# A change to a kernel

A Trainium2 kernel in raw Bass for eight cores. Each change is traced through the code before it is run; then its result is given, and at the end why.

## The inputs

From the reference program:

~~~python
kernel_name = 'mk_seq_postln_d1_jaxref_1024_9de2cf'
def setup_inputs(seed: int = 0):
    np.random.seed(seed)
    _w = jnp.asarray
    def _L0_attn_setup():
        import jax, jax.numpy as jnp
        import numpy as np
        INF = 1000000000.0
        D = 1024
        key = jax.random.key(seed)
        k_enc, k_r = jax.random.split(key)
        encoding = jax.random.normal(k_enc, (8, 2048, D), dtype=jnp.float32)
        R = jax.random.normal(k_r, (D, D), dtype=jnp.float32) / D
        return {'encoding': encoding, 'R': R}
    _L0_attn_in = _L0_attn_setup()
    def _L0_ffn_setup():
        import jax, jax.numpy as jnp
        import numpy as np
        QB = 127.0
        EPS = 1e-05
        def _ste(x, q):
            return x + jax.lax.stop_gradient(q - x)
        def bitlinear(x, W, b):
            w_scale = jnp.clip(jnp.mean(jnp.abs(W)), EPS, None)
            Wq = _ste(W, jnp.clip(jnp.round(W / w_scale), -1.0, 1.0) * w_scale)
            x_scale = jnp.clip(jnp.max(jnp.abs(x), axis=-1, keepdims=True), EPS, None)
            xq = _ste(x, jnp.clip(jnp.round(x * (QB / x_scale)), -QB - 1.0, QB) * (x_scale / QB))
            return jnp.einsum('bnd,hd->bnh', xq, Wq) + b
        key = jax.random.key(seed)
        k0, k1, k2 = jax.random.split(key, 3)
        B, N, D = (8, 4096, 1024)
        H = int(D * 4.0)
        x = jax.random.normal(k0, (B, N, D), dtype=jnp.float32)
        W1 = jax.random.normal(k1, (H, D), dtype=jnp.float32) * 0.02
        b1 = jnp.zeros((H,), dtype=jnp.float32)
        W2 = jax.random.normal(k2, (D, H), dtype=jnp.float32) * 0.02
        b2 = jnp.zeros((D,), dtype=jnp.float32)
        return {'x': x, 'W1': W1, 'b1': b1, 'W2': W2, 'b2': b2}
    _L0_ffn_in = _L0_ffn_setup()
    _d = {
        "L0_attn_encoding": _L0_attn_in["encoding"],
        "L0_attn_R": _L0_attn_in["R"],
        "L0_ffn_W1": _L0_ffn_in["W1"],
        "L0_ffn_b1": _L0_ffn_in["b1"],
        "L0_ffn_W2": _L0_ffn_in["W2"],
        "L0_ffn_b2": _L0_ffn_in["b2"],
    }
    _x0 = _d["L0_attn_encoding"]
    _d["L0_attn_encoding"] = jax.random.normal(jax.random.fold_in(jax.random.key(seed), 1), (8, 4096, 1024), dtype=_x0.dtype)
    del _x0
    return _d
~~~

## The kernel

This version passes the check below. Parts that the changes do not touch are left out, as marked.

~~~python
import numpy as np
import ml_dtypes
import contextlib
import concourse.bass as bass
import concourse.mybir as mybir
from concourse.bass_utils import run_bass_kernel_spmd
F32 = mybir.dt.float32
BF16 = mybir.dt.bfloat16
F16 = mybir.dt.float16
F8 = mybir.dt.float8e4
AF = mybir.ActivationFunctionType
ALU = mybir.AluOpType
AXX = mybir.AxisListType.X
RH = 1536.0
EPS = 1e-5
QB = 127.0
NEG = -1e9
NT = 32
T = NT * 128
D = 1024
H = 4096
NG = NT // 4
# ... lines 23 to 31 stand in the diff
    def __init__(self, sem):
        self.sem = sem
        self.n = 0
    def up(self):
        self.n += 1
        return self.sem
class Ring:
    def __init__(self):
        self.index = {}
        self.slot = {}
        self.prev = {}
        self.nth = {}
        self.latest = {}
        self.uses = {}
    def add(self, key, slot):
        self.index[key] = len(self.index)
        self.slot[key] = slot
        self.prev[key] = self.latest.get(slot)
        self.nth[key] = self.uses.get(slot, 0)
        self.latest[slot] = key
        self.uses[slot] = self.nth[key] + 1
def nsup_of(o):
    return (ORDER[o] + 4) // 4
def width_of(o, s):
    return min(512, 128 * (ORDER[o] + 1) - 512 * s)
def blocks_of(o):
    ns = nsup_of(o)
# ... lines 59 to 70 stand in the diff
        if o >= first:
            full = sum(tile_work(k) for k in range(first, last + 1))
# ... lines 73 to 81 stand in the diff
    enc = nc.dram_tensor("enc", [T, D], F32, kind="ExternalInput")
    r_mat = nc.dram_tensor("r_mat", [D, D], F32, kind="ExternalInput")
    w1t = nc.dram_tensor("w1t", [D, H], F32, kind="ExternalInput")
    w2t = nc.dram_tensor("w2t", [H, D], F32, kind="ExternalInput")
    b1r_i = nc.dram_tensor("b1r_i", [128, 1024], F32, kind="ExternalInput")
    b2r_i = nc.dram_tensor("b2r_i", [128, 512], F32, kind="ExternalInput")
    maski = nc.dram_tensor("maski", [128, 128], BF16, kind="ExternalInput")
    identi = nc.dram_tensor("identi", [128, 128], BF16, kind="ExternalInput")
    enct0 = nc.dram_tensor("enct0", [D, 512], F32, kind="ExternalInput")
    ones_i = nc.dram_tensor("ones_i", [128, 2], F32, kind="ExternalInput")
    out = nc.dram_tensor("out", [T, D], F32, kind="ExternalOutput")
    y1pre_h = nc.dram_tensor("y1pre_h", [T, D], F32, kind="Internal")
    w1q_h = nc.dram_tensor("w1q_h", [D, H // 2], BF16, kind="Internal")
    w2q_h = nc.dram_tensor("w2q_h", [H, D // 2], BF16, kind="Internal")
    with stack:
        def sbuf(name, shape, dt):
            return stack.enter_context(nc.sbuf_tensor(name, shape, dt))
        def sem(name):
            return stack.enter_context(nc.semaphore(name))
        big = sbuf("big", [128, 65536], BF16)
        med = sbuf("med", [128, 39424], BF16)
        junk = sbuf("junk", [128, 1024], F8)
# ... lines 104 to 110 stand in the diff
        s_encld = [sem(f"s_encld{j}") for j in range(8)]
        s_tr = [sem(f"s_tr{j}") for j in range(4)]
        s_rld = [sem(f"s_rld{j}") for j in range(8)]
# ... lines 114 to 122 stand in the diff
        s_nmax = sem("s_nmax")
# ... lines 124 to 132 stand in the diff
        s_dve = sem("s_dve")
        s_nhalf = sem("s_nhalf")
        s_brow = sem("s_brow")
        s_bias = sem("s_bias")
# ... lines 137 to 142 stand in the diff
        s_f = sem("s_f")
        s_g = sem("s_g")
        s_hq = sem("s_hq")
# ... lines 146 to 149 left out
        s_epiB = sem("s_epiB")
        s_rstdB = sem("s_rstdB")
        s_out = sem("s_out")
        s_outst = [sem(f"s_outst{j}") for j in range(NY)]
        block = stack.enter_context(nc.Block())
        def etm(k):
            return big[:, 1024 * k:1024 * (k + 1)]
        efm_all = big[:, 32768:65536].rearrange("p (c n) -> p c n", c=8)
        def efm(c, lo, hi):
            return big[:, 32768 + 4096 * c + lo:32768 + 4096 * c + hi]
        def Rsb(d):
            return med[:, 1024 * d:1024 * (d + 1)]
        def encR(e):
            return med[:, 8192 + 512 * e:8192 + 512 * (e + 1)]
        def A_sb(sl):
            return med[:, 12288 + 512 * sl:12288 + 512 * (sl + 1)]
        def AT_sb(sl):
# ... lines 167 to 178 stand in the diff
            return w8pairs(sl).bitcast(F8)
        def rstage(d):
            return big[:, 8192 + 2048 * d:8192 + 2048 * (d + 1)].bitcast(F32)
        def e0stage(c):
            return big[:, 24576 + 1024 * c:24576 + 1024 * (c + 1)].bitcast(F32)
        w1all = big[:, 16384:32768].bitcast(F8)
        def w1tb(d):
            return w1all[:, 4096 * d:4096 * (d + 1)]
        def w1pairs(d):
            return big[:, 16384 + 2048 * d:16384 + 2048 * (d + 1)]
        def w2pairs(c):
            return big[:, 32768 + 4096 * c + 2048:32768 + 4096 * (c + 1)]
        def w2tb(h):
            return w2pairs(h // 4).bitcast(F8)[:, 1024 * (h % 4):1024 * (h % 4 + 1)]
        hbig = big[:, 0:8192].bitcast(F32)
        hq_tm = big[:, 8192:12416]
        hq_half = hq_tm.bitcast(F16)
        def hq_fm(sl):
            return med[:, 8192 + 4224 * sl:8192 + 4224 * (sl + 1)]
        xq_tm = med[:, 0:1152]
        xf0 = med[:, 1152:2304]
        xscr = med[:, 2304:3328].bitcast(F16)
        b1r = med[:, 3328:4352]
        b2r = med[:, 4352:4864]
        b2st = med[:, 4864:5888].bitcast(F32)
        b1st = med[:, 5888:7936].bitcast(F32)
        xf1 = med[:, 16640:17792]
        sqB = med[:, 17792:18816]
# ... lines 207 to 217 stand in the diff
                col[name] = (sum(x[1] for x in col.values()), w)
            lo, w = col[name]
            return stats[:, lo:lo + w]
        sums = [st("sums0", 8), st("sums1", 8)]
# ... lines 222 to 234 stand in the diff
        wsi = [st("w1si"), st("w2si")]
        wpt = [st("w1pt"), st("w2pt")]
        wnt = [st("w1nt"), st("w2nt")]
        nmrA = st("nmrA")
# ... lines 239 to 253 left out
        uB = st("uB", 2)
        rstdB = st("rstdB", 2)
# ... lines 256 to 260 left out
        ps = Ring()
        freed = {}
        su = Ring()
        ar = Ring()
        at = Ring()
        n_cp = 0
        for o in range(NT):
            ns = nsup_of(o)
            for s in blocks_of(o):
# ... lines 270 to 276 stand in the diff
            for key in fills:
                ps.add(key, len(ps.index) % NB)
                if key[0] == "S" and key[2] >= ns - 2:
                    freed[key] = (s_exp, ar.index[o, key[2]] + 1)
                else:
                    n_cp += 1
                    freed[key] = (s_cp, n_cp)
# ... lines 284 to 292 stand in the diff
        pf = Ring()
        for i in range(NT):
            for sup in range(8):
                pf.add((i, sup), (8 * i + sup) % NB)
        def w_src(n):
            if n < 32:
                r, q = divmod(n, 4)
                return w1t[128 * r:128 * (r + 1), 1024 * q:1024 * (q + 1)]
            return w2t[128 * (n - 32):128 * (n - 31), :]
        def w_dst(n):
            if n < 32:
                r, q = divmod(n, 4)
                return w1q_h[128 * r:128 * (r + 1), 512 * q:512 * (q + 1)]
            return w2q_h[128 * (n - 32):128 * (n - 31), :]
        def sync_prog(q):
# ... lines 308 to 312 left out
            def xq_transp(i):
                q.wait_ge(s_xq, i + 1)
                if i >= 2:
                    q.wait_ge(s_f, pf.index[i - 2, 7] + 1)
                q.dma_start_transpose(xq_fm(i % 2).rearrange("p (b r) -> p b r", r=128),
                                      xq_tm).then_inc(s_xT, 16)
# ... lines 319 to 324 left out
            for o in range(NT + 1):
                if o < NT:
                    for s in blocks_of(o):
                        n = width_of(o, s)
                        q.wait_ge(s_exp, ar.index[o, s] + 1)
                        if at.prev[o, s] is not None:
                            q.wait_ge(s_avc, at.index[at.prev[o, s]] + 1)
                        q.dma_start_transpose(
                            AT_sb(at.slot[o, s])[:, 0:n].rearrange("p (b r) -> p b r", r=128),
                            A_sb(ar.slot[o, s])[:, 0:n]).then_inc(s_at[at.slot[o, s]], 16)
                while done < T_UPTO[o]:
# ... lines 336 to 346 stand in the diff
                        q.wait_ge(*av_done[NT - 1])
                    xq_transp(i + 1)
                for k in range(4):
# ... lines 350 to 352 left out
                    lo, hi = 8 * k, 8 * k + (9 if k == 3 else 8)
                    q.dma_start_transpose(
                        hq_fm(i % 2)[:, 128 * lo:128 * hi].rearrange("p (b r) -> p b r", r=128),
                        hq_tm[:, 128 * lo:128 * hi]).then_inc(s_hT[k], 16)
        def gpsimd_prog(q):
            seen = {"enc": 0, "ld": 0, "st": 0}
            def enc_loads(upto):
                while seen["enc"] < min(upto, NT):
                    k = seen["enc"]
                    if k >= 8:
                        q.wait_ge(s_encld[k % 8], 16 * (k // 8))
                    if k == 8:
# ... lines 365 to 428 stand in the diff
            for c in range(8):
# ... lines 430 to 465 stand in the diff
                if d % 2:
                    q.wait_ge(s_rld[d], 16)
                    q.copy(Rsb(d), rstage(d)).then_inc(s_rca, 1)
                else:
                    q.wait_ge(s_e0ld[d], 16)
                    q.copy(efm(d, 0, 512), e0stage(d)).then_inc(s_rca, 1)
            for o in range(NT + 1):
                if o < NT:
# ... lines 474 to 480 stand in the diff
                        if p is not None:
                            q.wait_ge(s_at[at.slot[p]], 16 * (at.nth[p] + 1))
# ... lines 483 to 503 stand in the diff
                        q.wait_ge(s_f, pf.index[i, sup] + 1)
                        if sup == 0 and i == 0:
                            q.wait_ge(*av_done[NT - 1])
                        if sup == 0 and i >= 1:
                            q.wait_ge(s_hq, 4 * i)
                        q.activation(hbig[:, 512 * sup:512 * (sup + 1)], bank[pf.slot[i, sup]][:, :], AF.Gelu,
                                     scale=s1c[:, i % 2:i % 2 + 1]).then_inc(s_g, 1)
                    if sup == 1 and i >= 2:
                        q.wait_ge(s_y2, i - 1)
                        if i >= 3:
# ... lines 514 to 529 stand in the diff
                    v.tensor_scalar(w8(j % 3), sl, wnt[w], None, ALU.is_lt, saturate=False).then_inc(own.up(), 1)
                    v.wait_ge(own.sem, own.n)
                    v.scalar_tensor_tensor(w8(j % 3), sl, wpt[w], w8(j % 3), ALU.is_gt,
                                           ALU.subtract, saturate=False).then_inc(s_wq, 1)
            def scale(w):
                v.wait_ge(s_ps, ps.index["W", w] + 1)
                v.tensor_scalar(wsb[w], bank[ps.slot["W", w]][:, 0:1], 1.0 / (D * H), EPS, ALU.mult,
                                ALU.max).then_inc(s_cp, 1)
                v.wait_ge(s_cp, freed["W", w][1])
                v.reciprocal(wsi[w], wsb[w]).then_inc(own.up(), 1)
                v.tensor_scalar(wpt[w], wsb[w], 0.5, None, ALU.mult).then_inc(own.up(), 1)
                v.tensor_scalar(wnt[w], wsb[w], -0.5, None, ALU.mult).then_inc(own.up(), 1)
            def encR_out(m):
                for e in range(8):
                    v.wait_ge(s_ps, ps.index["E", m, e] + 1)
                    v.tensor_copy(encR(e), bank[ps.slot["E", m, e]][:, :]).then_inc(s_cp, 1)
            def scores_out(o):
                ns = nsup_of(o)
                n, last = w_due(o - 1), w_due(o)
                for s in range(ns):
                    b = bank[ps.slot["S", o, s]]
                    v.wait_ge(s_ps, ps.index["S", o, s] + 1)
                    if s == 0 and o >= 1:
                        v.wait_ge(s_nmax, o)
                    if s < ns - 2:
                        if su.prev[o, s] is not None:
                            v.wait_ge(s_exp, ar.index[su.prev[o, s]] + 1)
                        v.tensor_scalar(S_sb(su.slot[o, s]), b[:, :], 1.0, None, ALU.mult, ALU.max,
                                        accum_out=bmax[:, s:s + 1]).then_inc(s_cp, 1)
                    else:
                        v.reduce_max(bmax[:, s:s + 1], b[:, 0:width_of(o, s)], axis=AXX).then_inc(own.up(), 1)
# ... lines 561 to 569 stand in the diff
                if o >= 2:
                    v.wait_ge(*exp_done[o - 2])
# ... lines 572 to 599 stand in the diff
                v.tensor_copy(b2r, b2st).then_inc(own.up(), 1)
                v.wait_ge(own.sem, own.n)
                v.scalar_tensor_tensor(b1r, b1r, ones_sb[:, 1:2], b1st, ALU.mult, ALU.add).then_inc(s_bias, 1)
# ... lines 603 to 613 stand in the diff
                v.tensor_scalar(xs1, xmx, EPS, 1.0 / QB, ALU.max, ALU.mult).then_inc(own.up(), 1)
                v.wait_ge(own.sem, own.n)
                v.reciprocal(cx, xs1).then_inc(own.up(), 1)
            def xprep_b(i):
                y = y1t(i % NY)
                v.wait_ge(own.sem, own.n)
                v.tensor_scalar(xscr, y, cx, RH, ALU.mult, ALU.add).then_inc(own.up(), 1)
                raw = own.n
                v.tensor_scalar(t1, cx, wsi[0], None, ALU.mult).then_inc(own.up(), 1)
                if i >= 2:
                    v.wait_ge(s_g, pf.index[i - 2, 7] + 1)
                v.tensor_scalar(s1c[:, i % 2:i % 2 + 1], xs1, wsb[0], None, ALU.mult)
# ... lines 626 to 628 left out
                v.tensor_scalar(xq_tm[:, 0:1024], xscr, RH, None, ALU.subtract)
                v.wait_ge(own.sem, own.n)
                hi, lo = hi_cols(xq_tm[:, 1024:1152]), lo_cols(xq_tm[:, 1024:1152])
                t4 = t1.unsqueeze(2).broadcast_to((128, 4, 2))
                v.tensor_copy(hi, t4).then_inc(own.up(), 1)
                v.wait_ge(own.sem, own.n)
                v.tensor_tensor(lo, t4, hi, ALU.subtract).then_inc(s_xq, 1)
            def red(i, sup):
                v.wait_ge(s_g, pf.index[i, sup] + 1)
                v.reduce_max(habs[:, sup:sup + 1], hbig[:, 512 * sup:512 * (sup + 1)], axis=AXX,
                             apply_absolute_value=True).then_inc(own.up(), 1)
            def quant_h(i):
                def scale(k):
                    if i >= 1:
                        v.wait_ge(s_hT[k], 16 * i)
                    v.tensor_scalar(hq_half[:, 1024 * k:1024 * (k + 1)], hbig[:, 1024 * k:1024 * (k + 1)],
                                    ch, RH, ALU.mult, ALU.add).then_inc(own.up(), 1)
# ... lines 646 to 650 left out
                hi, lo = hi_cols(hq_tm[:, 4096:4224]), lo_cols(hq_tm[:, 4096:4224])
                t4 = t2h.unsqueeze(2).broadcast_to((128, 4, 2))
                v.wait_ge(own.sem, own.n)
                v.reduce_max(hmx, habs, axis=AXX).then_inc(own.up(), 1)
                v.wait_ge(own.sem, own.n)
                v.tensor_scalar(xs2, hmx, EPS, 1.0 / QB, ALU.max, ALU.mult).then_inc(own.up(), 1)
                v.wait_ge(own.sem, own.n)
                v.reciprocal(ch, xs2).then_inc(own.up(), 1)
# ... lines 659 to 665 left out
                v.tensor_scalar(t2h, ch, wsi[1], None, ALU.mult).then_inc(own.up(), 1)
# ... lines 667 to 670 left out
                v.tensor_copy(hi, t4).then_inc(own.up(), 1)
# ... lines 672 to 674 left out
                v.tensor_tensor(lo, t4, hi, ALU.subtract).then_inc(s_hq, 1)
            def epi_a(i):
                y = y1t(i % NY)
                v.wait_ge(s_mm2, i + 1)
                v.scalar_tensor_tensor(y, pav[:, :], s2c[:, i % 2:i % 2 + 1], y, ALU.mult,
                                       ALU.add, accum_out=rowsB).then_inc(s_y2, 1)
                v.wait_ge(s_y2, i + 1)
                v.tensor_scalar(nmB[:, i % 2:i % 2 + 1], rowsB, -1.0 / 1024.0, None,
                                ALU.mult).then_inc(own.up(), 1)
            def epi_b(i):
                v.wait_ge(s_sqB, i + 1)
                v.wait_ge(own.sem, own.n)
                v.scalar_tensor_tensor(u2, rowsB, nmB[:, i % 2:i % 2 + 1], ssqB, ALU.mult,
                                       ALU.add).then_inc(own.up(), 1)
                v.wait_ge(own.sem, own.n)
                v.tensor_scalar(uB[:, i % 2:i % 2 + 1], u2, 1.0 / 1024.0, EPS, ALU.mult,
                                ALU.add).then_inc(s_epiB, 1)
            def final(i):
                y = y1t(i % NY)
                v.wait_ge(s_rstdB, i + 1)
                r = rstdB[:, i % 2:i % 2 + 1]
                v.tensor_tensor(nmrB, nmB[:, i % 2:i % 2 + 1], r, ALU.mult).then_inc(own.up(), 1)
                v.wait_ge(own.sem, own.n)
                v.tensor_scalar(y, y, r, nmrB, ALU.mult, ALU.add).then_inc(s_out, 1)
            v.memset(nhalf, -0.5).then_inc(s_nhalf, 1)
# ... lines 700 to 705 left out
                    v.tensor_copy(Rsb(d), rstage(d)).then_inc(s_rcv, 1)
            v.wait_ge(s_const, 48)
            encR_out(0)
# ... lines 709 to 738 stand in the diff
                if i >= 2:
                    epi_a(i - 2)
                if i < NT:
                    red(i, 0)
# ... lines 743 to 748 stand in the diff
                    red(i, 2)
                if i + 1 < NT:
                    xprep_b(i + 1)
# ... lines 752 to 757 stand in the diff
                    red(i, 5)
                    red(i, 6)
                    red(i, 7)
                    quant_h(i)
        def tensor_prog(t):
            def bank_free(key):
                if ps.prev[key] is not None:
                    by, n = freed[ps.prev[key]]
                    t.wait_ge(by, n)
            def enc_R_first():
                for e0, e1 in ((0, NB), (NB, 8)):
                    for d in range(8):
# ... lines 770 to 772 left out
                        for e in range(e0, e1):
                            if d == 0:
                                bank_free(("E", 0, e))
                            mm = t.matmul(bank[ps.slot["E", 0, e]][:, :], Rsb(d)[:, 128 * e:128 * (e + 1)],
# ... lines 777 to 790 left out
            def scores(o):
                qi, ns = ORDER[o], nsup_of(o)
# ... lines 793 to 805 left out
            def av(o):
                nb = ORDER[o] + 1
                if o >= 1:
                    t.wait_ge(s_avfree, o)
                todo = [(s, bb) for s in blocks_of(o) for bb in range(4 * s, min(4 * s + 4, nb))]
                for n, (s, bb) in enumerate(todo):
                    sl = at.slot[o, s]
                    if bb % 4 == 0:
                        t.wait_ge(s_at[sl], 16 * (at.nth[o, s] + 1))
# ... lines 815 to 817 left out
                    for hf in range(2):
                        mm = t.matmul(pav[:, 512 * hf:512 * (hf + 1)],
                                      AT_sb(sl)[:, 128 * (bb % 4):128 * (bb % 4 + 1)],
                                      etm(bb)[:, 512 * hf:512 * (hf + 1)], start=(n == 0),
                                      stop=(n == len(todo) - 1))
                        if hf == 1 and (n == len(todo) - 1 or todo[n + 1][0] != s):
                            mm.then_inc(s_avc, 1)
            def scale_sum(w):
                bank_free(("W", w))
                t.wait_ge(s_csum, w + 1)
                t.matmul(bank[ps.slot["W", w]][:, 0:1], csum[:, w:w + 1].broadcast_to((128, 128)),
                         ones_sb[:, 0:1], start=True, stop=True).then_inc(s_ps, 1)
            enc_R_first()
# ... lines 831 to 837 stand in the diff
                    if o % 4 == 3 and o + 1 < NT:
                        enc_R(o // 4 + 1)
                if o >= 1:
                    av(o - 1)
            def mm1(i):
                xf = xq_fm(i % 2)
                t.wait_ge(s_xT, 16 * (i + 1))
                for half in range(2):
                    if pf.prev[i, 4 * half + 3] is not None:
                        t.wait_ge(s_g, pf.index[pf.prev[i, 4 * half + 3]] + 1)
                    for g in range(4):
                        t.matmul(bank[pf.slot[i, 4 * half + g]][:, :], xf[32 * g:32 * g + 4, 1024:1152],
                                 b1r[32 * g:32 * g + 4, 512 * half:512 * (half + 1)], start=True, stop=False,
                                 tile_position=(32 * g, 0))
                    for g in range(4):
                        sup = 4 * half + g
                        for d in range(8):
                            if i == 0 and sup == 0:
# ... lines 856 to 878 left out
            t.wait_ge(s_avfree, NT)
# ... lines 880 to 928 left out
~~~

## The check

Each version is built for the chip and then run in the instruction-level simulator with its race detector on. The run must end, and the outputs must be finite and agree with the reference within bounds. A version can fail by a data race, a semaphore race, a deadlock, NaN or inf, wrong values, a read of memory that it has not written, or a refusal by the build. The simulator fills memory that was never written with NaN and refuses most reads of bytes that still belong to an earlier tile. The race detector takes semaphore waits and drains, with what follows from them, as order. Queue order serves between TensorE's matmuls and transposes, except in the row-tile case below; on another engine it does not order a compute instruction's write after an earlier compute instruction's read, whatever the distance. It also counts as data races, when nothing orders them, two engines on one PSUM bank and 32-partition quadrant, reads included; two matmuls from different row tiles of one tiling mode into one bank and quadrant; and two Pool instructions in which different Q7 cores both read or both write the same 16 partitions, the cores being counted from each operand's start partition. A wait on an engine's compute instruction covers its earlier compute instructions. Most reads of SBUF or PSUM bytes last written under another tensor's name are refused, padding included.

## Change 1, to the kernel above

~~~diff
--- before.py
+++ after.py
@@ -23,9 +23,8 @@
 MSTREAM = [0, 1, 2, 4, 5, 6, 7, 3]
 ORDER = [4 * m + j for m in MSTREAM for j in range(4)]
 LASTG = NT - 4
-NY = 8
+NY = 6
 NB = 6
-NL = 128
 NA = 6
 NS = 6
 class Tally:
@@ -59,12 +58,63 @@
     return list(range(max(ns - 2, 0), ns)) + list(range(max(ns - 2, 0)))
 def tile_work(o):
     return 4 * (ORDER[o] + 1) + (64 if o % 4 == 3 else 0)
-W_STEPS = [("sum", n) for n in range(32)]
-for _n in range(32):
-    W_STEPS += [("quant", _n), ("sum", 32 + _n)]
-W_STEPS += [("quant", 32 + _n) for _n in range(32)]
-W_PHASES = [(2, 12, 0, 32), (14, 20, 32, 96), (22, 26, 96, 128)]
-W_SLOT = [n % 5 if n < 32 else n % 3 for n in range(NL)]
+class Chunk:
+    def __init__(self, chunk, slot):
+        self.chunk = chunk
+        self.slot = slot
+        self.readers = []
+        self.nth = 0
+def weight_plan():
+    loads, steps = [], []
+    count = {"sum": 0, "quant": 0}
+    def load(chunk, slot):
+        loads.append(Chunk(chunk, slot))
+        return loads[-1]
+    def step(kind, c):
+        c.readers.append((kind, count[kind], len(steps)))
+        steps.append((kind, count[kind], c))
+        count[kind] += 1
+    rows = []
+    for n in range(32):
+        rows.append(load(n, n % 6))
+        step("sum", rows[-1])
+    stay = {c.slot: c for c in rows[26:]}
+    todo = list(range(26))
+    for slot in (4, 5):
+        step("quant", stay[slot])
+    sums = list(range(32, 64))
+    k = 0
+    for slot in range(4):
+        step("quant", stay[slot])
+        step("sum", load(sums.pop(0), slot))
+    while todo:
+        step("quant", load(todo.pop(0), k % 4))
+        k += 1
+        if len(sums) > 4:
+            step("sum", load(sums.pop(0), k % 4))
+            k += 1
+    rows = []
+    while sums:
+        rows.append(load(sums.pop(0), k % 4))
+        step("sum", rows[-1])
+        k += 1
+    for c in rows:
+        step("quant", c)
+    for n in range(32, 60):
+        step("quant", load(n, k % 4))
+        k += 1
+    return loads, steps
+W_LOADS, W_STEPS = weight_plan()
+W_QCHUNK = [c.chunk for kind, _, c in W_STEPS if kind == "quant"]
+W_PREV = []
+_last = {}
+for _c in W_LOADS:
+    W_PREV.append(_last.get(_c.slot, [None])[-1])
+    _last.setdefault(_c.slot, []).append(_c)
+    _c.nth = len(_last[_c.slot])
+W_MIXED = 32 + 64
+W_PHASES = [(4, 13, 0, 32), (15, 20, 32, W_MIXED), (22, 26, W_MIXED, 128)]
+SCALE_AT = (15, 22)
 def w_due(o):
     due = 0
     for first, last, lo, hi in W_PHASES:
@@ -73,9 +123,7 @@
             done = sum(tile_work(k) for k in range(first, min(o, last) + 1))
             due = lo + int(round((hi - lo) * done / full))
     return due
-def w_index(kind, n):
-    return [x[1] for x in W_STEPS if x[0] == kind].index(n)
-T_UPTO = [6, 8, 9, 10, 11, 12, 14, 16, 18, 20, 21] + [min(22 + o, NT) for o in range(22)]
+T_UPTO = [4, 4, 6, 8, 9, 10, 12, 12, 15, 18, 20, 20, 21, 22, 24, 24, 25, 26, 28, 28, 29, 30] + [NT] * 11
 def build_nc():
     stack = contextlib.ExitStack()
     nc = bass.Bass("TRN2", target_bir_lowering=False)
@@ -104,7 +152,7 @@
         mask_sb = sbuf("mask_sb", [128, 128], BF16)
         ident = sbuf("ident", [128, 128], BF16)
         ones_sb = sbuf("ones_sb", [128, 2], F32)
-        stats = sbuf("stats", [128, 272], F32)
+        stats = sbuf("stats", [128, 192], F32)
         bank = [stack.enter_context(nc.psum_tensor(f"bank{i}", [128, 512], F32)) for i in range(NB)]
         pav = stack.enter_context(nc.psum_tensor("pav", [128, 1024], F32))
         s_const = sem("s_const")
@@ -114,9 +162,8 @@
         s_e0ld = [sem(f"s_e0ld{j}") for j in range(8)]
         s_rcv = sem("s_rcv")
         s_rca = sem("s_rca")
-        s_eres = [sem(f"s_eres{j}") for j in range(3)]
-        s_y1st = [sem(f"s_y1st{j}") for j in range(3)]
-        s_wld = [sem(f"s_wld{j}") for j in range(5)]
+        s_ost = [sem(f"s_ost{j}") for j in range(2)]
+        s_wld = [sem(f"s_wld{j}") for j in range(6)]
         s_wst = [sem(f"s_wst{j}") for j in range(3)]
         s_ps = sem("s_ps")
         s_cp = sem("s_cp")
@@ -124,9 +171,8 @@
         s_exp = sem("s_exp")
         s_at = [sem(f"s_at{j}") for j in range(8)]
         s_avc = sem("s_avc")
+        s_rcp = sem("s_rcp")
         s_avfree = sem("s_avfree")
-        s_sqA = sem("s_sqA")
-        s_epiA = sem("s_epiA")
         s_wabs = sem("s_wabs")
         s_csum = sem("s_csum")
         s_wq = sem("s_wq")
@@ -137,6 +183,10 @@
         s_w1 = [sem(f"s_w1_{j}") for j in range(8)]
         s_w2 = [sem(f"s_w2_{j}") for j in range(8)]
         s_y1ld = [sem(f"s_y1ld{j}") for j in range(NY)]
+        s_xin = [sem(f"s_xin{j}") for j in range(3)]
+        s_ysum = sem("s_ysum")
+        s_sqA = sem("s_sqA")
+        s_epiA = sem("s_epiA")
         s_rstdA = sem("s_rstdA")
         s_xq = sem("s_xq")
         s_xT = sem("s_xT")
@@ -167,12 +217,12 @@
             return med[:, 15360 + 512 * sl:15360 + 512 * (sl + 1)]
         def S_sb(sl):
             return med[:, 19456 + 1024 * sl:19456 + 1024 * (sl + 1)].bitcast(F32)
-        def eres(sl):
+        def ost(sl):
             return med[:, 25600 + 2048 * sl:25600 + 2048 * (sl + 1)].bitcast(F32)
         def wslot(sl):
-            if sl < 3:
-                return med[:, 31744 + 2048 * sl:31744 + 2048 * (sl + 1)].bitcast(F32)
-            return big[:, 28672 + 2048 * (sl - 3):28672 + 2048 * (sl - 2)].bitcast(F32)
+            if sl < 4:
+                return med[:, 29696 + 2048 * sl:29696 + 2048 * (sl + 1)].bitcast(F32)
+            return big[:, 28672 + 2048 * (sl - 4):28672 + 2048 * (sl - 3)].bitcast(F32)
         def w8pairs(sl):
             return med[:, 37888 + 512 * sl:37888 + 512 * (sl + 1)]
         def w8(sl):
@@ -207,11 +257,13 @@
         def xq_fm(sl):
             return xf1 if sl else xf0
         def y1t(sl):
-            if sl < 3:
+            if sl < 2:
                 return wslot(sl)
-            if sl < 6:
-                return eres(sl - 3)
-            return med[:, 19456 + 2048 * (sl - 6):19456 + 2048 * (sl - 5)].bitcast(F32)
+            if sl < 5:
+                return med[:, 19456 + 2048 * (sl - 2):19456 + 2048 * (sl - 1)].bitcast(F32)
+            return ost(0)
+        def xin(sl):
+            return wslot(2 + sl) if sl < 2 else ost(1)
         col = {}
         def st(name, w=1):
             if name not in col:
@@ -222,13 +274,14 @@
         bmax = st("bmax", 8)
         nmax = st("nmax", 2)
         rcp = st("rcp", 2)
-        rows = st("rows")
+        t2 = st("t2")
+        nhalf = st("nhalf")
+        rows = st("rows", 2)
         msq = st("msq")
-        t2 = st("t2")
-        nmA = st("nmA", NT)
-        uA = st("uA", NT)
-        rstdA = st("rstdA", NT)
-        nhalf = st("nhalf", LASTG)
+        nmA = st("nmA", 4)
+        uA = st("uA", 2)
+        tA = st("tA")
+        rstdA = st("rstdA", 4)
         colab = [st("colab", 32), st("colab2", 32)]
         csum = st("csum", 2)
         wsb = [st("w1sb"), st("w2sb")]
@@ -270,7 +323,7 @@
                 ar.add((o, s), len(ar.index) % NA)
                 at.add((o, s), len(at.index) % 8)
             fills = [("E", 0, e) for e in range(8)] if o == 0 else []
-            fills += [("W", w) for w in range(2) if o == (14, 22)[w]]
+            fills += [("W", w) for w in range(2) if o == SCALE_AT[w]]
             fills += [("S", o, s) for s in range(ns)]
             if o % 4 == 3 and o + 1 < NT:
                 fills += [("E", o // 4 + 1, e) for e in range(8)]
@@ -284,9 +337,6 @@
             for s in range(ns - 2):
                 su.add((o, s), len(su.index) % NS)
         n_exp = len(ar.index)
-        wr = Ring()
-        for n in range(NL):
-            wr.add(n, W_SLOT[n])
         av_done = [(s_avc, ar.index[o, blocks_of(o)[-1]] + 1) for o in range(NT)]
         exp_done = [(s_exp, ar.index[o, blocks_of(o)[-1]] + 1) for o in range(NT)]
         wst_all = [22, 21, 21]
@@ -336,11 +386,10 @@
                     enc_transp(done)
                     done += 1
                 if o >= 1:
-                    qi, j = ORDER[o - 1], (o - 1) % 3
+                    qi, j = ORDER[o - 1], (o - 1) % 2
                     q.wait_ge(s_avfree, o)
-                    q.dma_start(y1pre_h[128 * qi:128 * (qi + 1), :], eres(j)).then_inc(s_y1st[j], 16)
-                if o == NT - 1:
-                    xq_transp(0)
+                    q.dma_start(y1pre_h[128 * qi:128 * (qi + 1), :], ost(j)).then_inc(s_ost[j], 16)
+            xq_transp(0)
             for i in range(NT):
                 if i + 1 < NT:
                     if i == 0:
@@ -365,64 +414,58 @@
                         q.wait_ge(s_rcv, 8)
                         q.wait_ge(s_rca, 8)
                     if k == 28:
-                        q.wait_ge(s_wabs, 32)
+                        w_stores(2)
                     q.dma_start(etm(k), enc[128 * k:128 * (k + 1), :]).then_inc(s_encld[k % 8], 16)
                     seen["enc"] += 1
-            def eres_load(o):
-                q.dma_start(eres(o % 3), enc[128 * ORDER[o]:128 * (ORDER[o] + 1), :]).then_inc(
-                    s_eres[o % 3], 16)
             def w_stores(upto):
                 while seen["st"] < upto:
                     j = seen["st"]
                     q.wait_ge(s_wq, j + 1)
-                    q.dma_start(w_dst(j), w8pairs(j % 3)).then_inc(s_wst[j % 3], 16)
+                    q.dma_start(w_dst(W_QCHUNK[j]), w8pairs(j % 3)).then_inc(s_wst[j % 3], 16)
                     seen["st"] += 1
             def w_loads(o):
-                while seen["ld"] < NL:
+                while seen["ld"] < len(W_LOADS):
                     n = seen["ld"]
-                    p = wr.prev[n]
+                    c, p = W_LOADS[n], W_PREV[n]
                     if p is not None:
-                        if p >= w_due(o):
+                        kind, j, at_step = p.readers[-1]
+                        if at_step >= w_due(o):
                             break
-                        kind, c = W_STEPS[p]
                         if kind == "sum":
-                            q.wait_ge(s_wabs, w_index("sum", c) + 1)
+                            q.wait_ge(s_wabs, j + 1)
                         else:
-                            w_stores(w_index("quant", c) + 1)
-                    if n in (3, 4):
+                            w_stores(j + 1)
+                    if n in (4, 5):
                         q.wait_ge(s_rcv, 8)
                         q.wait_ge(s_rca, 8)
-                    q.dma_start(wslot(W_SLOT[n]), w_src(W_STEPS[n][1])).then_inc(s_wld[W_SLOT[n]], 16)
+                    q.dma_start(wslot(c.slot), w_src(c.chunk)).then_inc(s_wld[c.slot], 16)
                     seen["ld"] += 1
             def y1_load(k):
-                q.wait_ge(s_y1st[k % 3], 16 * (k // 3 + 1))
-                q.dma_start(y1t(k % NY), y1pre_h[128 * ORDER[k]:128 * (ORDER[k] + 1), :]).then_inc(
-                    s_y1ld[k % NY], 16)
+                q.wait_ge(s_ost[k % 2], 16 * (k // 2 + 1))
+                rows_of = slice(128 * ORDER[k], 128 * (ORDER[k] + 1))
+                q.dma_start(y1t(k % NY), y1pre_h[rows_of, :]).then_inc(s_y1ld[k % NY], 16)
+                q.dma_start(xin(k % 3), enc[rows_of, :]).then_inc(s_xin[k % 3], 16)
+            def rstd_first(k):
+                q.wait_ge(s_epiA, k + 1)
+                q.tensor_tensor(rstdA[:, k % 4:k % 4 + 1], uA[:, k % 2:k % 2 + 1], nhalf,
+                                ALU.pow).then_inc(s_rstdA, 1)
             q.wait_ge(s_rld[4], 16)
             enc_loads(8)
-            for o in range(3):
-                eres_load(o)
             for o in range(NT + 1):
-                enc_loads(T_UPTO[o] + 5)
                 if o >= 1:
                     w_loads(o)
+                enc_loads(T_UPTO[o] + 5 if o < 11 else T_UPTO[o] + 3)
                 if o == LASTG - 1:
                     w_stores(64)
-                if 2 <= o < NT - 1:
-                    q.wait_ge(s_sqA, o - 1)
-                    q.wait_ge(s_y1st[(o + 1) % 3], 16 * ((o - 2) // 3 + 1))
-                    eres_load(o + 1)
                 if o == LASTG:
                     q.wait_ge(s_ps, ps.index["E", NG - 1, 7] + 1)
                     q.dma_start(b1st, b1r_i[:, :]).then_inc(s_brow, 16)
                     q.dma_start(b2st, b2r_i[:, :]).then_inc(s_brow, 16)
-                    q.wait_ge(s_wq, 64)
-                if o == LASTG + 1:
-                    for k in range(3):
+                    for k in range(2):
                         y1_load(k)
+                if o == NT - 1:
                     q.wait_ge(s_nhalf, 1)
-                    q.wait_ge(s_epiA, LASTG)
-                    q.tensor_tensor(rstdA[:, 0:LASTG], uA[:, 0:LASTG], nhalf, ALU.pow).then_inc(s_rstdA, 1)
+                    rstd_first(0)
             q.wait_ge(*av_done[NT - 1])
             for j in range(3):
                 q.wait_ge(s_wst[j], 16 * wst_all[j])
@@ -430,36 +473,51 @@
                 q.dma_start(w2pairs(c).rearrange("p (r c) -> p r c", r=4),
                             w2q_h[512 * c:512 * (c + 1), :].rearrange(
                                 "(r p) c -> p r c", r=4, p=128)).then_inc(s_w2[c], 16)
-            q.wait_ge(s_epiA, NT)
-            q.tensor_tensor(rstdA[:, LASTG:NT], uA[:, LASTG:NT], nhalf[:, 0:NT - LASTG],
-                            ALU.pow).then_inc(s_rstdA, 1)
-            for j in range(3):
-                q.wait_ge(s_y1st[j], 16 * ((NT - 1 - j) // 3 + 1))
+            for j in range(2):
+                q.wait_ge(s_ost[j], 16 * (NT // 2))
+            q.wait_ge(*av_done[NT - 1])
+            for k in range(2, 4):
+                if k == 3:
+                    q.wait_ge(s_ysum, 1)
+                y1_load(k)
+            rstd_first(1)
             for i in range(NT + 2):
-                if i + 3 < NT:
-                    k = i + 3
+                if i + 2 < NT:
+                    rstd_first(i + 2)
+                k = i + 4
+                if k < NT:
+                    q.wait_ge(s_ysum, k - 2)
                     if k >= NY:
                         q.wait_ge(s_outst[k % NY], 16 * (k // NY))
                     y1_load(k)
                 if i >= 2:
                     n = i - 2
                     q.wait_ge(s_epiB, n + 1)
-                    q.tensor_tensor(rstdB[:, n % 2:n % 2 + 1], uB[:, n % 2:n % 2 + 1], nhalf[:, 0:1],
+                    q.tensor_tensor(rstdB[:, n % 2:n % 2 + 1], uB[:, n % 2:n % 2 + 1], nhalf,
                                     ALU.pow).then_inc(s_rstdB, 1)
                     q.wait_ge(s_out, n + 1)
                     q.dma_start(out[128 * ORDER[n]:128 * (ORDER[n] + 1), :],
                                 y1t(n % NY)).then_inc(s_outst[n % NY], 16)
             for j in range(NY):
-                q.wait_ge(s_outst[j], 16 * (NT // NY))
+                q.wait_ge(s_outst[j], 16 * ((NT - 1 - j) // NY + 1))
         def scalar_prog(q):
             def w_sums(lo, hi):
-                for n in range(lo, hi):
-                    kind, c = W_STEPS[n]
+                for kind, j, c in W_STEPS[lo:hi]:
                     if kind == "sum":
-                        sl = W_SLOT[n]
-                        q.wait_ge(s_wld[sl], 16 * (wr.nth[n] + 1))
-                        q.activation(wslot(sl), wslot(sl), AF.Abs,
-                                     accum_out=colab[c // 32][:, c % 32:c % 32 + 1]).then_inc(s_wabs, 1)
+                        q.wait_ge(s_wld[c.slot], 16 * c.nth)
+                        if j >= 1:
+                            q.wait_ge(s_wabs, j)
+                        q.activation(junk[:, :], wslot(c.slot), AF.Abs, saturate=False,
+                                     accum_out=colab[j // 32][:, j % 32:j % 32 + 1]).then_inc(s_wabs, 1)
+            def square_first(k):
+                q.wait_ge(s_ysum, k + 1)
+                if k >= 1:
+                    q.wait_ge(s_epiA, k)
+                    q.wait_ge(s_sqA, k)
+                else:
+                    q.wait_ge(s_wabs, 64)
+                q.activation(junk[:, :], y1t(k % NY), AF.Square, scale=1.0 / 32.0, accum_out=msq,
+                             saturate=False).then_inc(s_sqA, 1)
             for d in range(8):
                 q.dma_start(e0stage(d), enct0[128 * d:128 * (d + 1), :]).then_inc(s_e0ld[d], 16)
             for d in range(8):
@@ -474,7 +532,7 @@
                     ns = nsup_of(o)
                     q.wait_ge(s_nmax, o + 1)
                     if o >= 2:
-                        q.wait_ge(s_avfree, o - 1)
+                        q.wait_ge(s_rcp, o - 1)
                     for s in blocks_of(o):
                         w = width_of(o, s)
                         p = ar.prev[o, s]
@@ -483,21 +541,24 @@
                         src = bank[ps.slot["S", o, s]][:, 0:w] if s >= ns - 2 else S_sb(su.slot[o, s])
                         q.activation(A_sb(ar.slot[o, s])[:, 0:w], src, AF.Exp, bias=nmax[:, o % 2:o % 2 + 1],
                                      accum_out=sums[o % 2][:, s:s + 1]).then_inc(s_exp, 1)
-                    w_sums(w_due(o - 1), w_due(o))
                 if o >= 1:
-                    q.wait_ge(s_avfree, o)
-                    if o >= 2:
-                        q.wait_ge(s_epiA, o - 1)
-                        q.wait_ge(s_sqA, o - 1)
-                    q.activation(junk[:, :], eres((o - 1) % 3), AF.Square, scale=1.0 / 32.0,
-                                 accum_out=msq, saturate=False).then_inc(s_sqA, 1)
+                    j = (o - 1) % 2
+                    q.wait_ge(*av_done[o - 1])
+                    q.wait_ge(s_rcp, o)
+                    if o >= 3:
+                        q.wait_ge(s_ost[j], 16 * ((o - 1) // 2))
+                    q.activation(ost(j), pav[:, :], AF.Copy, scale=rcp[:, j:j + 1]).then_inc(s_avfree, 1)
+                w_sums(w_due(o - 1), w_due(o))
                 if o == LASTG - 1:
                     for j in range(3):
                         q.wait_ge(s_wst[j], 16 * wst_all[j])
+                if o == NT - 1:
+                    square_first(0)
                 if o == LASTG:
                     for d in (4, 5, 6, 7, 0, 1, 2, 3):
                         q.wait_ge(s_avc, at.index[LASTG - 1, 4 + d // 2] + 1)
                         q.dma_start(w1pairs(d), w1q_h[128 * d:128 * (d + 1), :]).then_inc(s_w1[d], 16)
+            square_first(1)
             for i in range(NT + 2):
                 for sup in range(8):
                     if i < NT:
@@ -514,16 +575,16 @@
                             q.wait_ge(s_epiB, i - 2)
                             q.wait_ge(s_sqB, i - 2)
                         q.activation(sqB, y1t((i - 2) % NY), AF.Square, accum_out=ssqB).then_inc(s_sqB, 1)
+                    if sup == 3 and i + 2 < NT:
+                        square_first(i + 2)
         def vector_prog(v):
             own = Tally(s_dve)
             def quant_w(lo, hi):
-                for n in range(lo, hi):
-                    kind, c = W_STEPS[n]
+                for kind, j, c in W_STEPS[lo:hi]:
                     if kind != "quant":
                         continue
-                    j = w_index("quant", c)
-                    w, sl = c // 32, wslot(W_SLOT[n])
-                    v.wait_ge(s_wld[W_SLOT[n]], 16 * (wr.nth[n] + 1))
+                    w, sl = c.chunk // 32, wslot(c.slot)
+                    v.wait_ge(s_wld[c.slot], 16 * c.nth)
                     v.wait_ge(own.sem, own.n)
                     if j >= 3:
                         v.wait_ge(s_wst[j % 3], 16 * (j // 3))
@@ -561,9 +622,11 @@
                     if s % 2 and s < ns - 1:
                         while n < last and W_STEPS[n][0] != "quant":
                             n += 1
-                        if n < last and (n < w_due(o - 1) + 3 or n >= 96):
+                        if n < last and (n < w_due(o - 1) + 4 or n >= W_MIXED):
                             quant_w(n, n + 1)
                             n += 1
+                    if s == 0 and o >= 1:
+                        reciprocal_sum(o - 1)
                 if ns > 2:
                     v.wait_ge(s_cp, freed["S", o, ns - 3][1])
                 v.wait_ge(own.sem, own.n)
@@ -572,28 +635,31 @@
                 v.tensor_reduce(nmax[:, o % 2:o % 2 + 1], bmax[:, 0:ns], AXX, ALU.max,
                                 negate=True).then_inc(s_nmax, 1)
                 return n
-            def att_epi_a(o):
-                ns, sl = nsup_of(o), o % 2
-                y = eres(o % 3)
+            def reciprocal_sum(o):
                 v.wait_ge(*exp_done[o])
-                v.reduce_sum(t2, sums[sl][:, 0:ns], axis=AXX).then_inc(own.up(), 1)
-                v.wait_ge(own.sem, own.n)
-                v.reciprocal(rcp[:, sl:sl + 1], t2).then_inc(own.up(), 1)
-                v.wait_ge(s_eres[o % 3], 16 * (o // 3 + 1))
-                v.wait_ge(own.sem, own.n)
-                v.wait_ge(*av_done[o])
-                v.scalar_tensor_tensor(y, pav[:, :], rcp[:, sl:sl + 1], y, ALU.mult,
-                                       ALU.add, accum_out=rows).then_inc(s_avfree, 1)
-                v.wait_ge(s_avfree, o + 1)
-                v.tensor_scalar(nmA[:, o:o + 1], rows, -1.0 / 1024.0, None, ALU.mult).then_inc(own.up(), 1)
-            def att_epi_b(o):
-                v.wait_ge(s_sqA, o + 1)
-                v.wait_ge(own.sem, own.n)
-                v.scalar_tensor_tensor(t2, nmA[:, o:o + 1], nmA[:, o:o + 1], msq, ALU.mult,
-                                       ALU.subtract).then_inc(own.up(), 1)
-                v.wait_ge(own.sem, own.n)
-                v.tensor_scalar(uA[:, o:o + 1], t2, -1.0, EPS, ALU.mult, ALU.add).then_inc(s_epiA, 1)
-                v.wait_ge(s_epiA, o + 1)
+                v.wait_ge(own.sem, own.n)
+                v.reduce_sum(t2, sums[o % 2][:, 0:nsup_of(o)], axis=AXX).then_inc(own.up(), 1)
+                v.wait_ge(own.sem, own.n)
+                if o >= 2:
+                    v.wait_ge(s_avfree, o - 1)
+                v.reciprocal(rcp[:, o % 2:o % 2 + 1], t2).then_inc(s_rcp, 1)
+            def ysum(k):
+                y = y1t(k % NY)
+                v.wait_ge(s_y1ld[k % NY], 16 * (k // NY + 1))
+                v.wait_ge(s_xin[k % 3], 16 * (k // 3 + 1))
+                v.wait_ge(own.sem, own.n)
+                v.scalar_tensor_tensor(y, y, 1.0, xin(k % 3), ALU.mult, ALU.add,
+                                       accum_out=rows[:, k % 2:k % 2 + 1]).then_inc(s_ysum, 1)
+                v.wait_ge(s_ysum, k + 1)
+                v.tensor_scalar(nmA[:, k % 4:k % 4 + 1], rows[:, k % 2:k % 2 + 1], -1.0 / 1024.0, None,
+                                ALU.mult).then_inc(own.up(), 1)
+            def variance(k):
+                nm = nmA[:, k % 4:k % 4 + 1]
+                v.wait_ge(s_sqA, k + 1)
+                v.wait_ge(own.sem, own.n)
+                v.scalar_tensor_tensor(tA, nm, nm, msq, ALU.mult, ALU.subtract).then_inc(own.up(), 1)
+                v.wait_ge(own.sem, own.n)
+                v.tensor_scalar(uA[:, k % 2:k % 2 + 1], tA, -1.0, EPS, ALU.mult, ALU.add).then_inc(s_epiA, 1)
             def bias_split():
                 v.wait_ge(s_brow, 32)
                 v.tensor_copy(b1r, b1st).then_inc(own.up(), 1)
@@ -603,11 +669,13 @@
                 v.scalar_tensor_tensor(b2r, b2r, ones_sb[:, 1:2], b2st, ALU.mult, ALU.add).then_inc(s_bias, 1)
             def xprep_a(i):
                 y = y1t(i % NY)
-                v.wait_ge(s_y1ld[i % NY], 16 * (i // NY + 1))
-                v.wait_ge(s_rstdA, 1 if i < LASTG else 2)
-                v.tensor_tensor(nmrA, nmA[:, i:i + 1], rstdA[:, i:i + 1], ALU.mult).then_inc(own.up(), 1)
-                v.wait_ge(own.sem, own.n)
-                v.tensor_scalar(y, y, rstdA[:, i:i + 1], nmrA, ALU.mult, ALU.add).then_inc(own.up(), 1)
+                r = rstdA[:, i % 4:i % 4 + 1]
+                v.wait_ge(s_sqA, i + 1)
+                v.wait_ge(s_rstdA, i + 1)
+                v.wait_ge(own.sem, own.n)
+                v.tensor_tensor(nmrA, nmA[:, i % 4:i % 4 + 1], r, ALU.mult).then_inc(own.up(), 1)
+                v.wait_ge(own.sem, own.n)
+                v.tensor_scalar(y, y, r, nmrA, ALU.mult, ALU.add).then_inc(own.up(), 1)
                 v.wait_ge(own.sem, own.n)
                 v.reduce_max(xmx, y, axis=AXX, apply_absolute_value=True).then_inc(own.up(), 1)
                 v.wait_ge(own.sem, own.n)
@@ -709,30 +777,30 @@
             for o in range(NT + 1):
                 if o < NT:
                     for w in range(2):
-                        if o == (14, 22)[w]:
+                        if o == SCALE_AT[w]:
                             scale(w)
                     rest = scores_out(o)
-                    if o >= 2:
-                        att_epi_b(o - 2)
                     if o % 4 == 3 and o + 1 < NT:
                         encR_out(o // 4 + 1)
                     for w in range(2):
-                        if o == (13, 21)[w]:
+                        if o == SCALE_AT[w] - 1:
                             v.wait_ge(s_wabs, 32 * (w + 1))
                             v.reduce_sum(csum[:, w:w + 1], colab[w], axis=AXX).then_inc(s_csum, 1)
                     quant_w(rest, w_due(o))
                 if o == NT:
-                    att_epi_b(NT - 2)
-                if o >= 1:
-                    att_epi_a(o - 1)
+                    reciprocal_sum(NT - 1)
                 if o == NT - 2:
                     v.wait_ge(s_ps, ps.index["E", NG - 1, 7] + 1)
                     bias_split()
+                    ysum(0)
+                if o == NT - 1:
+                    variance(0)
+                    ysum(1)
                     v.memset(xq_tm[:, 1024:1152], 0.0).then_inc(own.up(), 1)
                     v.wait_ge(own.sem, own.n)
                     xprep_a(0)
                     xprep_b(0)
-            att_epi_b(NT - 1)
+            variance(1)
             v.memset(hq_tm[:, 4096:4224], 0.0).then_inc(own.up(), 1)
             v.wait_ge(own.sem, own.n)
             for i in range(NT + 2):
@@ -743,6 +811,8 @@
                     red(i, 1)
                 if i >= 2:
                     epi_b(i - 2)
+                if i + 2 < NT:
+                    ysum(i + 2)
                 if i + 1 < NT:
                     xprep_a(i + 1)
                 if i < NT:
@@ -752,6 +822,8 @@
                 if i < NT:
                     red(i, 3)
                     red(i, 4)
+                if i + 2 < NT:
+                    variance(i + 2)
                 if i >= 2:
                     final(i - 2)
                 if i < NT:
@@ -831,7 +903,7 @@
             t.wait_ge(s_const, 48)
             for o in range(NT + 1):
                 for w in range(2):
-                    if o == (14, 22)[w]:
+                    if o == SCALE_AT[w]:
                         scale_sum(w)
                 if o < NT:
                     scores(o)
~~~

### Trace

1. Hunks in order.
 - Constants: NY 8 to 6, NL removed.
 - `weight_plan` replaces W_STEPS/W_SLOT: 6 slots, chunks shared by a sum and a quant. T_UPTO, W_PHASES and SCALE_AT are new.
 - `stats` 272 to 192 columns.
 - Semaphores: s_eres/s_y1st out; s_ost[2], s_wld[6], s_rcp, s_xin[3], s_ysum in.
 - Layout: `ost` and `wslot` move in `med`; y1t has 6 slots; `xin` is new.
 - Sync stores `ost(j)`; xq_transp(0) moves after the loop.
 - Gpsimd: w_loads before enc_loads, y1_load also loads `xin`, per-tile rstd_first, tail loop uses k = i + 4.
 - Scalar: Abs into `junk`, square_first, and pav scaled by `rcp` into `ost`.
 - Vector: reciprocal_sum, ysum, variance, new call places.
 - Tensor: SCALE_AT.

2. Layout of `med` in bf16 columns. S_sb is 19456..25600, ost 25600..29696, wslot 0-3 29696..37888, w8 37888..39424. These abut without overlap and end at the size of `med`. Slots 4 and 5 are `big` 28672..32768, which is etm(28..31) and e0stage(4..7). Loads 4 and 5 wait `s_rcv`/`s_rca` 8, which closes e0stage. etm(28) is loaded after `w_stores(2)`, which waits s_wq 2. Rows 28 and 29 sit in slots 4 and 5 and are quants 0 and 1, so their readers are done.

3. Step counts. 32 sums, 2 quants (34), 4 pairs (42), 24 pairs (90), 2 quants (92), 4 sums (96), 4 quants (100), 28 quants (128). W_MIXED = 96 agrees. Quants 0-31 are W1 and all 64 sums occur.

4. Can a quant inside scores_out wait on a sum that the scalar engine does only at the end of the same o? Below W_MIXED the guard is `n < w_due(o - 1) + 4`. Step 46 uses slot 0, whose previous reader is step 42, a gap of 4. Steps 42 and 44 have previous readers 35 and 39, larger gaps. Every such reader is below w_due(o - 1), so it belongs to an earlier o, and the guard closes the question.

5. Are stores issued in time for `v.wait_ge(s_wst[j % 3], 16 * (j // 3))`? Quant 3 needs store 0; the load for step 35 calls w_stores(3). Quant 9 (step 48) needs store 6 (step 42), issued by the load for step 46. Quant 35 needs store 32, issued by the load for step 100. Quant 63 needs store 60, but the last load (step 127, previous reader quant 59) issues only up to store 59. Store 60 comes from `w_stores(64)` at o = 27, which the Pool queue reaches without anything that the blocked vector queue owes. Slow, but it proceeds.

6. Encoding prefetch. At o = 11 enc_R needs tiles 16-19, and T_UPTO[10] = 20. At o = 19 it needs 28, and T_UPTO[18] = 28. At o = 23 it needs 32, and T_UPTO[22] = 32. At o = 3 it needs 8, and sync transposes tiles 6 and 7 at o = 3 after exp(3). exp(3) needs nmax(3) and `s_rcp` 2, both of which the vector queue makes before encR_out. No cycle.

7. pav and ost. The scalar copy waits `av_done[o - 1]`, `s_rcp` o, and from o = 3 `s_ost[j]` at 16*((o-1)//2); at o = 3 that is 16, the store of tile 0. av(o) waits s_avfree o. Writing `rcp[o % 2]` waits s_avfree o - 1, which is copy(o - 2). `sums` reuse waits s_rcp o - 1. `t2` is rewritten after an own wait that covers the older reciprocal through a later reduce_max. All are ordered.

8. Prologue of the second part. y1_load(0) and (1) at o = 28 follow w_stores(64), so wslots 0-3 are free. ysum(0) runs at vector o = 30. square_first(0) waits s_ysum 1 and s_wabs 64. variance(0) waits s_sqA 1. rstd_first(0) is issued at Pool o = 31, and xprep_a(0) waits s_rstdA 1. y1_load(2) and (3) wait both s_ost at 256 and av_done[31]; y1_load(3) overwrites xin(0) after s_ysum 1. This part proceeds.

9. Small columns: variance(i+2) rewrites uA[i % 2] after xprep_a(i+1) has waited s_rstdA i+2, so rstd_first(i) is done. The printed `stats` columns reach about 120 with csum and the scales, and the hidden names look few; no overflow can be shown.

10. Now the Pool tail loop. Question: does the y1t ring of 6 fit a prefetch of 4? Lines: `k = i + 4`, `q.wait_ge(s_ysum, k - 2)`, `if k >= NY: q.wait_ge(s_outst[k % NY], 16 * (k // NY))`, `y1_load(k)`. Below them: `if i >= 2: n = i - 2 ... q.dma_start(out..., y1t(n % NY)).then_inc(s_outst[n % NY], 16)`.
 - i = 0: k = 4, below 6, no s_outst wait; no output store.
 - i = 1: k = 5, same.
 - i = 2: k = 6, so the queue waits `s_outst[0]` ≥ 16. The previous occupant of slot 0 is tile 0.

11. Who raises s_outst[0]? Only output DMAs, the first of them for n = 0. That DMA is issued by this same Pool queue at i = 2, below the wait. At i = 0 and 1 the branch `if i >= 2` has not run, so s_outst[0] is 0. The Pool sequence stands on a wait that only its own later instruction can satisfy.

12. Does the former code explain why it was safe? There NY = 8 and k = i + 3: the first wait is at i = 5 for tile 0, whose store went out at i = 2. The new distance is k - 6 = i - 2, exactly the tile stored in the same trip, after the wait. No other printed engine increments s_outst.

13. Consequence: rstdB for n = 0 is not computed, so `final(0)` waits s_rstdB 1 for ever, and the vector, scalar and tensor queues stop after it. The earlier wait `s_ysum` 4 at i = 2 is met: ysum(3) runs at vector i = 1 on tile 3, already loaded. rstd_first(4) at i = 2 needs variance(4), at vector i = 2 just before `final(0)`, and y1_load(4) came at i = 0. So the queue does reach the s_outst wait.

14. Forecast: the hang at Pool i = 2 is certain on every schedule. The accesses checked before that point were closed by their waits, so no race, NaN or refusal is expected first. The run should end in a deadlock.

Verdict before the run: it deadlocks (chance of passing: 3 in 100).

### Result

The version deadlocked.

~~~text
DeadlockException: Deadlock detected!
simulate(): machine quiescent with 5 timeline(s) still parked — deadlock:
  Core 0: PL waits for an instruction of its own.
  Core 0: PL is stuck at I-15051 (EventSemaphore, just before kernel.py:446): s_outst0 (Sem208) is 0 and must be >= 16. PL I-15058 (DMACopy, kernel.py:499) would add 16, but comes 7 instructions after this wait, on the same engine; 5 more instructions would add to it.
  Core 0: DVE is stuck at I-4023 (EventSemaphore, just before kernel.py:764): s_rstdB (Sem206) is 0 and must be >= 1. PL I-15056 (TensorTensor, kernel.py:496) would add 1, but comes 5 instructions after I-15051, where PL is stuck; 31 more instructions would add to it.
  Core 0: SP is stuck at I-652 (EventSemaphore, just before kernel.py:403): s_hq (Sem197) is 8 and must be >= 9. DVE I-4045 (TensorScalarPtr, kernel.py:717) would add 1, but comes 22 instructions after I-4023, where DVE is stuck; 119 more instructions would add to it.
  Core 0: PE is stuck at I-10368 (EventSemaphore, just before kernel.py:921): s_g (Sem196) is 24 and must be >= 26. ACT I-1786 (Activation, kernel.py:570) would add 1, but comes 1 instruction after I-1785, where ACT is stuck; 231 more instructions would add to it.
  Core 0: ACT is stuck at I-1785 (EventSemaphore, just before kernel.py:570): s_hq (Sem197) is 8 and must be >= 12. DVE I-4045 (TensorScalarPtr, kernel.py:717) would add 1, but comes 22 instructions after I-4023, where DVE is stuck; 119 more instructions would add to it.
~~~

## Trying a fix

Steps 10 to 12 found it: PL's I-15051 is the wait s_outst0 >= 16 for k = 6, and I-15058, the store of tile 0, comes 7 instructions later. In each trip the store must precede the wait. Moving the load below it keeps NY = 6 and the k = i + 4 distance.

~~~diff
--- before.py
+++ after.py
@@ -485,10 +485,4 @@
                 if i + 2 < NT:
                     rstd_first(i + 2)
-                k = i + 4
-                if k < NT:
-                    q.wait_ge(s_ysum, k - 2)
-                    if k >= NY:
-                        q.wait_ge(s_outst[k % NY], 16 * (k // NY))
-                    y1_load(k)
                 if i >= 2:
                     n = i - 2
@@ -499,4 +493,10 @@
                     q.dma_start(out[128 * ORDER[n]:128 * (ORDER[n] + 1), :],
                                 y1t(n % NY)).then_inc(s_outst[n % NY], 16)
+                k = i + 4
+                if k < NT:
+                    q.wait_ge(s_ysum, k - 2)
+                    if k >= NY:
+                        q.wait_ge(s_outst[k % NY], 16 * (k // NY))
+                    y1_load(k)
             for j in range(NY):
                 q.wait_ge(s_outst[j], 16 * ((NT - 1 - j) // NY + 1))
~~~

Trip i now issues store i - 2, waits for it and loads tile i + 4, which vector needs only in trip i + 2, so no new cycle forms. The s_ysum wait still frees the xin slot, and the store counts 6, 6, 5, 5, 5, 5 match the closing waits. The remaining risk is a race or wrong values in the steady loop, which the hang hid; its reuse of nmA, uA, rstdA and msq traces as ordered. Chance of passing: 87 in 100.

The patched version passed the check.

The run confirms the patched order through both parts of the kernel; on a chip it was not run. The patch cures the fault: tile 0's store no longer stands below the wait for it. `NY = 6` and `k = i + 4` stay. From i = 2 the `xin` load, which needs only `s_ysum`, also sits behind the output store of tile i - 2; the `s_outst` wait already stood above that load. No other printed place needs mending.

## Why change 1 failed

A wait must not stand above the only instructions of its own queue that can satisfy it, since one instruction stream cannot pass its own unmet wait. This follows from the program order of `gpsimd_prog`. Before the change, `NY = 8` and `k = i + 3` put the first such wait at i = 5, three trips after tile 0's store.

A chip would hang too: the Trainium skill's page on debugging hangs names unsatisfiable semaphore waits as a cause (not run).

The trace in hindsight. Steps 10 to 12 decided it and hold: trips i = 0, 1 and 2 were run with k = 4, 5 and 6, and the release was looked for on the same queue. Step 13 also holds: `s_ysum` 4 and `rstd_first(4)` are met before the block, and DVE stops at `s_rstdB` as forecast. It leaves out SP, which stops as well.

Step 1 slips in one place: `ost` does not move in `med`, since it starts at column 25600 as `eres` did, with two slots in place of three; only `wslot` moves.

The patched version keeps the weight plan, the `ost` handling and the prologue of steps 2 to 9, so the simulator accepts them there; that settles nothing about a chip. Step 9's column total counts printed names only; whether all the columns fit depends on left-out lines too, as the step says.

To carry over. When a change alters a ring's size or its prefetch distance, find the first trip whose load waits for a slot's release, and check that, where the same queue issues that release, it does so before the wait, not later in that trip or in a later one.
